# A change to a kernel

A Trainium2 kernel in raw Bass. Each change is traced through the code before it is run; then its result is given, and at the end why.

## The inputs

From the reference program:

~~~python
kernel_name = 'mk_prb_d1_jaxref_r4_1d2902'
_drawn_inputs = setup_inputs
def setup_inputs(seed: int=0):
    np.random.seed(seed)
    _w = jnp.asarray
    def _L0_attn_setup():
        import jax, jax.numpy as jnp
        import numpy as np
        import math
        H = 512
        NH = 16
        HD = H // NH
        THETA = 10000.0
        def rotate_half(x):
            x1, x2 = (x[..., :HD // 2], x[..., HD // 2:])
            return jnp.concatenate((-x2, x1), axis=-1)
        def rope_tables(seq_len, dtype):
            inv_freq = 1.0 / THETA ** (np.arange(0, HD, 2, dtype=np.float32) / HD)
            t = np.arange(seq_len, dtype=np.float32)
            freqs = np.einsum('i,j->ij', t, inv_freq)
            emb = np.concatenate((freqs, freqs), axis=-1)
            return (jnp.asarray(np.cos(emb), dtype), jnp.asarray(np.sin(emb), dtype))
        key = jax.random.key(seed)
        ks = jax.random.split(key, 5)
        B, S = (2, 512)
        scale = 1.0 / math.sqrt(H)
        return {'hidden_states': jax.random.normal(ks[0], (B, S, H), jnp.float32), 'Wq': jax.random.normal(ks[1], (H, H), jnp.float32) * scale, 'Wk': jax.random.normal(ks[2], (H, H), jnp.float32) * scale, 'Wv': jax.random.normal(ks[3], (H, H), jnp.float32) * scale, 'Wo': jax.random.normal(ks[4], (H, H), jnp.float32) * scale}
    _L0_attn_in = _L0_attn_setup()
    def _L0_ffn_setup():
        import jax, jax.numpy as jnp
        import numpy as np
        E = 64
        K = 4
        H = 512
        I = 384
        C = 64
        B, S = (1, 512)
        key = jax.random.key(seed)
        ks = jax.random.split(key, 8)
        sh = 1.0 / np.sqrt(H).astype(np.float32)
        si = 1.0 / np.sqrt(I).astype(np.float32)
        return {'x': jax.random.normal(ks[0], (B, S, H), jnp.float32), 'w_router': jax.random.normal(ks[1], (E, H), jnp.float32) * sh, 'w_gate': jax.random.normal(ks[2], (E, H, I), jnp.float32) * sh, 'w_up': jax.random.normal(ks[3], (E, H, I), jnp.float32) * sh, 'w_down': jax.random.normal(ks[4], (E, I, H), jnp.float32) * si, 'w_sh_gate': jax.random.normal(ks[5], (H, I), jnp.float32) * sh, 'w_sh_up': jax.random.normal(ks[6], (H, I), jnp.float32) * sh, 'w_sh_down': jax.random.normal(ks[7], (I, H), jnp.float32) * si}
    _L0_ffn_in = _L0_ffn_setup()
    _d = {'L0_attn_hidden_states': _L0_attn_in['hidden_states'], 'L0_attn_Wq': _L0_attn_in['Wq'], 'L0_attn_Wk': _L0_attn_in['Wk'], 'L0_attn_Wv': _L0_attn_in['Wv'], 'L0_attn_Wo': _L0_attn_in['Wo'], 'L0_ffn_w_router': _L0_ffn_in['w_router'], 'L0_ffn_w_gate': _L0_ffn_in['w_gate'], 'L0_ffn_w_up': _L0_ffn_in['w_up'], 'L0_ffn_w_down': _L0_ffn_in['w_down'], 'L0_ffn_w_sh_gate': _L0_ffn_in['w_sh_gate'], 'L0_ffn_w_sh_up': _L0_ffn_in['w_sh_up'], 'L0_ffn_w_sh_down': _L0_ffn_in['w_sh_down']}
    _x0 = _d['L0_attn_hidden_states']
    _d['L0_attn_hidden_states'] = jax.random.normal(jax.random.fold_in(jax.random.key(seed), 1), (8, 512, 512), dtype=_x0.dtype)
    del _x0
    return _d
def setup_inputs(seed=0):
    import zlib
    import numpy as np
    out = dict(_drawn_inputs(seed))
    spreads = {}
    factors = {}
    for name, (base, spread) in spreads.items():
        noise = np.random.default_rng([zlib.crc32(name.encode()), seed]).standard_normal(out[name].shape)
        drawn = base * np.exp(spread * noise) if base else spread * noise
        out[name] = jnp.asarray(drawn.astype(out[name].dtype))
    for name, factor in factors.items():
        out[name] = (out[name] * factor).astype(out[name].dtype)
    return out
~~~

## The kernel

This version passes the check below. Parts that the changes do not touch are left out, as marked.

~~~python
from contextlib import ExitStack
import numpy as np
import concourse.bass as bass
from concourse import mybir
ALU = mybir.AluOpType
ACT = mybir.ActivationFunctionType
AX_X = mybir.AxisListType.X
F32 = mybir.dt.float32
F32R = mybir.dt.float32r
BF16 = mybir.dt.bfloat16
U32 = mybir.dt.uint32
START = 1
FIRST = 16
P = 128
B, S, H = 8, 512, 512
NH, HD = 16, 32
E, TOPK, CAP, I = 64, 4, 64, 384
T = B * S
NT = S // P
KC = H // P
IC = I // P
NG = NH * HD // P
GH = NH // NG
PAIRS = E // 2 // B
assert PAIRS == NG
SCALE = HD ** -0.5
EPS = 1e-5
SPLIT = 3 * HD
SHIFT = SPLIT + 2
KOFF = (0, 512, 1024, 896)
PW = 1280
def split_weights(nc, act, dve, stage, parts, loaded, loads, hi_done, lo_done, n, who):
    src = stage[:, 0:parts[0].shape[1] * parts[0].shape[2]].rearrange("p (a b) -> p a b", b=parts[0].shape[2])
    if who == "act":
        act.wait_ge(loaded, loads)
        nc.scalar.activation(parts[0], src, ACT.Copy).then_inc(hi_done, 1)
    else:
        dve.wait_ge(loaded, loads)
        dve.wait_ge(hi_done, n + 1)
        nc.vector.tensor_tensor(parts[1], src, parts[0].bitcast(F32), ALU.subtract).then_inc(lo_done, 1)
def three_products(nc, out, left, right, chunks):
    last = None
    terms = [(c, a, b) for c in chunks for a, b in ((0, 0), (0, 1), (1, 0))]
    for m, (c, a, b) in enumerate(terms):
        last = nc.tensor.matmul(out, left(a, c), right(b, c), start=(m == 0), stop=(m == len(terms) - 1))
    return last
def build(nc, d):
    with ExitStack() as whole:
        def sbw(name, shape, dt=F32):
            return whole.enter_context(nc.sbuf_tensor(name, shape, dt))
        ident = sbw("ident", [P, P])
        w_parts = [sbw(f"w_{'hl'[a]}", [P, 4, KC, H], F32R) for a in range(2)]
        stage_one(nc, d, ident, w_parts)
        stage_two(nc, d, ident, w_parts)
def stage_one(nc, d, ident, w_parts):
    with ExitStack() as ctx:
        def sb(name, shape, dt=F32):
            return ctx.enter_context(nc.sbuf_tensor(name, shape, dt))
        def sem(name):
            return ctx.enter_context(nc.semaphore(name))
        counts = []
        def count(name):
            counts.append(sem(name))
            return counts[-1]
        def banks(name, n):
            return [ctx.enter_context(nc.psum_tensor(f"{name}{j}", [P, 512], F32)) for j in range(n)]
        tp, gt, up, yb = banks("tp", 2), banks("gt", 2), banks("up", 2), banks("yb", 2)
        stage = sb("stage", [P, KC * H])
        sg = [sb(f"sg_{a}", [P, KC, I], F32R) for a in "hl"]
        su = [sb(f"su_{a}", [P, KC, I], F32R) for a in "hl"]
        sd = [sb(f"sd_{a}", [P, IC, H], F32R) for a in "hl"]
        wr = [sb(f"wr_{a}", [P, KC, P], F32R) for a in "hl"]
        x_in = sb("x_in", [P, 2, NT, H])
        xn = sb("xn", [P, NT, H])
        xT = [sb(f"xT_{a}", [P, KC, S], F32R) for a in "hl"]
        h = sb("h", [P, 2, S])
        hT = [sb(f"hT_{a}", [P, IC, S], F32R) for a in "hl"]
        y_out = sb("y_out", [P, 2, H])
        stat = sb("stat", [P, NT, 6])
        mv = sb("mv", [P, NT, 2])
        veps = sb("veps", [P, NT])
        rstd = sb("rstd", [P, NT])
        neg_half = sb("neg_half", [P, NT])
        idle = sb("idle", [P, 1])
        pool_idle = sb("pool_idle", [P, 1])
        lgT = sb("lgT", [P, S])
        lg = sb("lg", [P, NT, E])
        top = sb("top", [P, NT, 8])
# ... lines 89 to 98 left out
        before = sb("before", [P, E])
# ... lines 100 to 102 left out
        ones_b = sb("ones_b", [P, P], BF16)
# ... lines 104 to 109 left out
        entry = sb("entry", [P, 2, NT * TOPK, 2])
        const_in = sem("const_in")
        init_done = sem("init_done")
        w_loaded = sem("w_loaded")
        w_hi, w_lo = sem("w_hi"), sem("w_lo")
        x_loaded = [count(f"x_loaded{u}") for u in range(2)]
        x_free = [count(f"x_free{u}") for u in range(2)]
        dv = count("dv")
        var_ready, rstd_ready, pool_const = count("var_ready"), count("rstd_ready"), sem("pool_const")
        xn_ready, xn_stored = count("xn_ready"), count("xn_stored")
        tp_full, logits_read, rank_read = count("tp_full"), count("logits_read"), count("rank_read")
        xT_hi, xT_lo = count("xT_hi"), count("xT_lo")
        lgT_ready, ex_in, ex_ready = count("lgT_ready"), count("ex_in"), count("ex_ready")
        gu_full = count("gu_full")
        tanh_ready, h_ready, hT_hi, hT_lo = count("tanh_ready"), count("h_ready"), count("hT_hi"), count("hT_lo")
        y_full = count("y_full")
        y_ready, y_stored = count("y_ready"), [count(f"y_stored{u}") for u in range(2)]
        chosen_ready = count("chosen_ready")
        entry_ready, entry_done = count("entry_ready"), [sem(f"entry_done{u}") for u in range(2)]
        xv = d["x"].rearrange("(n t p) c -> n p t c", t=NT, p=P)
        xnv = d["xn_rows"][0:T, :].rearrange("(n t p) c -> n p t c", t=NT, p=P)
        ov = d["out"][0:T, :].rearrange("(n t p) c -> n t p c", t=NT, p=P)
        weights = [(d["sh_gate"].rearrange("(k p) i -> p k i", p=P), sg, I),
                   (d["sh_up"].rearrange("(k p) i -> p k i", p=P), su, I),
                   (d["sh_down"].rearrange("(k p) i -> p k i", p=P), sd, H),
                   (d["wrT2"].rearrange("(k p) i -> p k i", p=P), wr, P)]
        weights += [(d["wT"][j].rearrange("(k p) o -> p k o", p=P), [w[:, j] for w in w_parts], H)
                    for j in range(4)]
        NW = len(weights)
        CONSTS = [(ident, "ident"), (iota_e, "iota_e"), (lower, "lower"), (tok, "tok0"), (spill, "spill0")]
        TP_LOGITS_T, TP_LOGITS, TP_RANK, TP_N = KC, KC + 1, KC + 2, KC + 3
        def tp_use(i, u, k):
            m = TP_N * u + k
            return m % 2, START + 2 * TP_N * i + m + 1
        def tp_released(n, k):
            read, value = [(logits_read, n), (rank_read, n), (xT_lo, KC * n + 1), (xT_lo, KC * n + 2),
                           (xT_lo, KC * n + 3), (xT_lo, KC * n + 4), (lgT_ready, n + 1)][k]
            return read, START + value
        def both(body, eng):
            with eng.Fori(0, B // 2) as i:
                for u in range(2):
                    body(i, u)
        block = ctx.enter_context(nc.Block())
        @block.sync
        def _(sp):
            for s in counts:
                sp.sem_inc(s, START)
            for t, name in CONSTS:
                sp.dma_start(t[:], d[name]).then_inc(const_in, 16)
            sp.dma_start(d["out"][T:T + CAP, :], d["zeros"]).then_inc(init_done, 16)
            for n, (src, parts, width) in enumerate(weights):
                if n:
                    sp.wait_ge(w_hi, n)
                    sp.wait_ge(w_lo, n)
                chunks = src.shape[1]
                sp.dma_start(stage[:, 0:chunks * width].rearrange("p (k n) -> p k n", k=chunks), src)\
                    .then_inc(w_loaded, 16)
            def sequence(i, u):
                n = 2 * i + u
                sp.wait_ge(x_free[u], START + i)
                sp.dma_start(x_in[:, u], xv[bass.ds(n, 1)].rearrange("o p t c -> p (o t) c"))\
                    .then_inc(x_loaded[u], 16)
                sp.wait_ge(xn_ready, START + n + 1)
                sp.dma_start(xnv[bass.ds(n, 1)].rearrange("o p t c -> p (o t) c"), xn[:]).then_inc(xn_stored, 16)
                for t in range(NT):
                    sp.wait_ge(y_ready, START + NT * n + t + 1)
                    sp.dma_start(ov[bass.ds(n, 1), t].rearrange("o p c -> p (o c)"), y_out[:, t % 2])\
                        .then_inc(y_stored[t % 2], 16)
            both(sequence, sp)
            sp.wait_ge(init_done, 16)
            sp.wait_ge(xn_stored, START + 16 * B)
            for u in range(2):
                sp.wait_ge(y_stored[u], START + 16 * B * NT // 2)
        @block.gpsimd
        def _(pool):
            nc.gpsimd.memset(neg_half[:], -0.5).then_inc(pool_const, 1)
            nc.gpsimd.dma_start(d["slots"][0:E * CAP, :], d["slots0"]).then_inc(entry_done[0], FIRST)
            nc.gpsimd.dma_start(d["xn_rows"][T:T + CAP, :], d["zeros"]).then_inc(entry_done[1], FIRST)
            pool.wait_ge(pool_const, 1)
            for u in range(2):
                pool.wait_ge(entry_done[u], FIRST)
            def sequence(i, u):
                n = 2 * i + u
                pool.wait_ge(var_ready, START + n + 1)
                nc.gpsimd.tensor_tensor(rstd[:], veps[:], neg_half[:], ALU.pow).then_inc(rstd_ready, 1)
                pool.wait_ge(entry_ready, START + n + 1)
                nc.gpsimd.tensor_tensor(pool_idle[:], neg_half[:, 0:1], neg_half[:, 1:2], ALU.add)
                for k in range(NT * TOPK):
                    nc.gpsimd.indirect_dma_start(
                        out=d["slots"], out_offset=bass.IndirectOffsetOnAxis(ap=row_u[:, u, k:k + 1], axis=0),
                        in_=entry[:, u, k, :], in_offset=None).then_inc(entry_done[u], 16)
            both(sequence, pool)
            for u in range(2):
                pool.wait_ge(entry_done[u], FIRST + 16 * NT * TOPK * B // 2)
        @block.scalar
        def _(act):
            for n, (src, parts, width) in enumerate(weights):
                split_weights(nc, act, None, stage, [parts[0][:], parts[1][:]], w_loaded, 16 * (n + 1),
                              w_hi, w_lo, n, "act")
            def sequence(i, u):
                n = 2 * i + u
                act.wait_ge(gu_full, START + IC * n)
                for k in range(KC):
                    b, full = tp_use(i, u, k)
                    act.wait_ge(tp_full, full)
                    nc.scalar.activation(xT[0][:, k], tp[b][:], ACT.Copy).then_inc(xT_hi, 1)
                b, full = tp_use(i, u, TP_LOGITS_T)
                act.wait_ge(tp_full, full)
                nc.scalar.activation(lgT[:], tp[b][:], ACT.Copy).then_inc(lgT_ready, 1)
                for c in range(IC):
                    m = IC * u + c
                    act.wait_ge(gu_full, START + 2 * IC * i + m + 1)
                    act.wait_ge(hT_lo, START + 2 * IC * i + max(m - 1, 0))
                    nc.scalar.activation(h[:, m % 2], gt[m % 2][:], ACT.Tanh, scale=0.5).then_inc(tanh_ready, 1)
                    act.wait_ge(h_ready, START + 2 * IC * i + m + 1)
                    if c == 0:
                        act.wait_ge(y_full, START + NT * n)
                    nc.scalar.activation(hT[0][:, c], h[:, m % 2], ACT.Copy).then_inc(hT_hi, 1)
                    if c == 1:
                        act.wait_ge(ex_in, START + n + 1)
                        nc.scalar.activation(ex[:], ex[:], ACT.Exp).then_inc(ex_ready, 1)
            both(sequence, act)
        @block.vector
        def _(dve):
            dve.wait_ge(const_in, 16 * len(CONSTS))
            nc.vector.memset(before[:], 0.0)
            nc.vector.memset(before_b[:], 0.0)
            nc.vector.memset(ones_b[:], 1.0)
            nc.vector.tensor_copy(lower_b[:], lower[:]).then_inc(chosen_ready, 1)
            for n, (src, parts, width) in enumerate(weights):
                split_weights(nc, None, dve, stage, [parts[0][:], parts[1][:]], w_loaded, 16 * (n + 1),
                              w_hi, w_lo, n, "dve")
            CHAIN = 22
            def sequence(i, u):
                n = 2 * i + u
                links = [0]
                def link(ins):
                    links[0] += 1
                    ins.then_inc(dv, 1)
                    dve.wait_ge(dv, START + CHAIN * n + links[0])
                def apart():
                    nc.vector.memset(idle[:], 0.0)
                dve.wait_ge(x_loaded[u], START + 16 * (i + 1))
                for t in range(NT):
                    last = nc.vector.bn_stats(stat[:, t], x_in[:, u, t])
                link(last)
                apart()
                for t in range(NT):
                    last = nc.vector.bn_aggr(mv[:, t], stat[:, t])
                link(last)
                nc.vector.tensor_scalar(veps[:], mv[:, :, 1], EPS, None, ALU.add).then_inc(var_ready, 1)
                dve.wait_ge(rstd_ready, START + n + 1)
                dve.wait_ge(xn_stored, START + 16 * n)
                dve.wait_ge(xT_lo, START + KC * n)
                for t in range(NT):
                    last = nc.vector.tensor_scalar(xn[:, t], x_in[:, u, t], mv[:, t, 0:1], rstd[:, t:t + 1],
                                                   ALU.subtract, ALU.mult)
                last.then_inc(xn_ready, 1)
                for k in range(KC):
                    b, full = tp_use(i, u, k)
                    dve.wait_ge(xT_hi, START + KC * n + k + 1)
                    nc.vector.tensor_tensor(xT[1][:, k], tp[b][:], xT[0][:, k].bitcast(F32), ALU.subtract)\
                        .then_inc(xT_lo, 1)
                def gate(c):
                    m = IC * u + c
                    dve.wait_ge(tanh_ready, START + 2 * IC * i + m + 1)
                    hb = h[:, m % 2]
                    link(nc.vector.scalar_tensor_tensor(out=hb, in0=hb, scalar=1.0, in1=gt[m % 2][:],
                                                        op0=ALU.add, op1=ALU.mult))
                    nc.vector.scalar_tensor_tensor(out=hb, in0=hb, scalar=0.5, in1=up[m % 2][:],
                                                   op0=ALU.mult, op1=ALU.mult)\
                        .then_inc(h_ready, 1)
                    dve.wait_ge(hT_hi, START + 2 * IC * i + m + 1)
                    nc.vector.tensor_tensor(hT[1][:, c], hb, hT[0][:, c].bitcast(F32), ALU.subtract)\
                        .then_inc(hT_lo, 1)
                b, full = tp_use(i, u, TP_LOGITS)
                gate(0)
                dve.wait_ge(tp_full, full)
                link(nc.vector.tensor_copy(lg[:], tp[b][:].rearrange("p (t e) -> p t e", t=NT)[:, :, 0:E]))
                apart()
                for t in range(NT):
                    last = nc.vector.max(top[:, t], lg[:, t])
                link(last)
                apart()
                for t in range(NT):
                    last = nc.vector.max_index(top_i[:, t], top[:, t], lg[:, t])
                last.then_inc(logits_read, 1)
                link(nc.vector.tensor_tensor(ex[:], top[:, :, 0:TOPK], top[:, :, 0:1].to_broadcast([P, NT, TOPK]),
                                             ALU.subtract))
# ... lines 299 to 305 left out
                link(nc.vector.tensor_tensor(pr[:, :, 0:2], oh[:, :, 0:2], oh[:, :, 2:4], ALU.add))
                nc.vector.tensor_tensor(chosen[:], pr[:, :, 0], pr[:, :, 1], ALU.add).then_inc(chosen_ready, 1)
                gate(1)
                dve.wait_ge(ex_ready, START + n + 1)
# ... lines 310 to 313 left out
                                        esum[:].unsqueeze(2).to_broadcast([P, NT, TOPK]), ALU.mult)
                link(nc.vector.tensor_copy(entry[:, u, :, 0].rearrange("p (t j) -> p t j", j=TOPK),
                                           tok[:].unsqueeze(2).to_broadcast([P, NT, TOPK])))
                gate(2)
                for t in range(NT):
                    yu = t % 2
                    dve.wait_ge(y_full, START + NT * n + t + 1)
                    dve.wait_ge(y_stored[yu], START + 16 * (2 * n + t // 2))
                    last = nc.vector.tensor_tensor(y_out[:, yu], yb[yu][:], x_in[:, u, t], ALU.add)\
                        .then_inc(y_ready, 1)
                b, full = tp_use(i, u, TP_RANK)
                dve.wait_ge(tp_full, full)
                rank = tp[b][:, 0:NT * E].rearrange("p (t e) -> p t e", e=E)
                nc.vector.tensor_tensor(pr, oh, rank.unsqueeze(2).to_broadcast([P, NT, TOPK, E]), ALU.mult)\
                    .then_inc(rank_read, 1)
                dve.wait_ge(rank_read, START + n + 1)
                link(nc.vector.reduce_sum(place[:], prod[:], AX_X))
                nc.vector.tensor_scalar(fits[:], place[:], float(CAP), None, ALU.is_lt)
# ... lines 332 to 336 left out
                nc.vector.tensor_copy(row_u[:, u], row[:]).then_inc(entry_ready, 1)
                nc.vector.tensor_scalar(tok[:], tok[:], float(S), None, ALU.add).then_inc(x_free[u], 1)
                nc.vector.tensor_scalar(spill[:], spill[:], float(S * TOPK), None, ALU.add)
                link(nc.vector.tensor_tensor(pr[:, 0:2, 0], chosen[:, 0:2], chosen[:, 2:4], ALU.add))
                link(nc.vector.tensor_tensor(chosen_sum[:], pr[:, 0, 0], pr[:, 1, 0], ALU.add))
                link(nc.vector.tensor_tensor(before[:], before[:], chosen_sum[:], ALU.add))
                link(nc.vector.tensor_copy(before_b[:], before[:]))
                assert links[0] == CHAIN, links[0]
            both(sequence, dve)
        @block.tensor
        def _(pe):
            pe.wait_ge(const_in, 16 * len(CONSTS))
            pe.wait_ge(w_lo, NW)
            pe.wait_ge(chosen_ready, START + 1)
            def sequence(i, u):
                n = 2 * i + u
                pe.wait_ge(xn_ready, START + n + 1)
                for k in range(KC):
                    b, _ = tp_use(i, u, k)
                    pe.wait_ge(*tp_released(n, k))
                    for t in range(NT):
                        last = nc.tensor.transpose(tp[b][:, t * P:(t + 1) * P], xn[:, t, k * P:(k + 1) * P], ident[:])
                    last.then_inc(tp_full, 1)
                pe.wait_ge(xT_lo, START + KC * (n + 1))
                b, _ = tp_use(i, u, TP_LOGITS_T)
                pe.wait_ge(*tp_released(n, TP_LOGITS_T))
                three_products(nc, tp[b][:], lambda a, k: wr[a][:, k], lambda a, k: xT[a][:, k], range(KC))\
                    .then_inc(tp_full, 1)
                for c in range(IC):
                    m = IC * u + c
                    pe.wait_ge(h_ready, START + 2 * IC * i + max(m - 1, 0))
                    for w, bank in ((sg, gt), (su, up)):
                        last = three_products(nc, bank[m % 2][:], lambda a, k: w[a][:, k, c * P:(c + 1) * P],
                                              lambda a, k: xT[a][:, k], range(KC))
                    last.then_inc(gu_full, 1)
                    if c == 0:
                        b, _ = tp_use(i, u, TP_LOGITS)
                        pe.wait_ge(lgT_ready, START + n + 1)
                        pe.wait_ge(*tp_released(n, TP_LOGITS))
                        for t in range(NT):
                            last = nc.tensor.transpose(tp[b][:, t * P:(t + 1) * P], lgT[:, t * P:(t + 1) * P], ident[:])
                        last.then_inc(tp_full, 1)
                last = None
                b, _ = tp_use(i, u, TP_RANK)
                pe.wait_ge(*tp_released(n, TP_RANK))
                pe.wait_ge(chosen_ready, START + n + 2)
                pe.wait_ge(gu_full, START + 2 * IC * i + IC * (u + 1))
                rank = tp[b][:, 0:NT * E]
                nc.tensor.matmul(rank, lower_b[:], chosen[:].rearrange("p t e -> p (t e)"), start=True, stop=False)
                for t in range(NT - 1):
                    later = NT - 1 - t
                    nc.tensor.matmul(tp[b][:, (t + 1) * E:NT * E], ones_b[:],
                                     chosen[:, t:t + 1].to_broadcast([P, later, E]), start=False, stop=False)
                nc.tensor.matmul(rank, ones_b[:], before_b[:].unsqueeze(1).to_broadcast([P, NT, E]),
                                 start=False, stop=True).then_inc(tp_full, 1)
                for t in range(NT):
                    yu = t % 2
                    if t == 0:
                        pe.wait_ge(hT_lo, START + IC * (n + 1))
                    pe.wait_ge(y_ready, START + NT * n + max(t - 1, 0))
                    last = three_products(nc, yb[yu][:], lambda a, c: hT[a][:, c, t * P:(t + 1) * P],
                                          lambda a, c: sd[a][:, c], range(IC))
                    last.then_inc(y_full, 1)
            both(sequence, pe)
def stage_two(nc, d, ident, w_parts):
    with ExitStack() as ctx:
        def sb(name, shape, dt=F32):
            return ctx.enter_context(nc.sbuf_tensor(name, shape, dt))
        def sem(name):
            return ctx.enter_context(nc.semaphore(name))
        counts = []
        def count(name):
            counts.append(sem(name))
            return counts[-1]
        def bank(name):
            return ctx.enter_context(nc.psum_tensor(name, [P, 512], F32))
# ... lines 413 to 421 left out
        parts = sb("parts", [P, 2, NT, GH, SPLIT], F32R)
# ... lines 423 to 444 left out
        pool_idle = sb("pool_idle2", [P, 48])
        idle = sb("idle2", [P, 10 * NG])
# ... lines 447 to 460 left out
        gu_full, tanh_ready, gated, he_ready = count("gu_full2"), count("tanh_ready2"), count("gated"), count("he_ready")
# ... lines 462 to 471 left out
        S_PIECES = s_pieces([P * (t + 1) for t in range(NT)])
        T_PIECES = s_pieces([P * (NT - t) for t in range(NT)])
        EXPS = sum(len(x) for x in T_PIECES)
# ... lines 475 to 477 left out
        def stack_uses(g):
            return [(("stack", g, h, j), (q_ready, k_ready)[j], GH * g + h + 1) for h in range(GH) for j in range(2)]
# ... lines 480 to 492 left out
        RING_N = len(uses)
# ... lines 494 to 497 left out
        def bank_of(*name):
            return ring[number[name] % 4]
        def full(i, *name):
            return ring_full, START + RING_N * i + number[name] + 1
# ... lines 502 to 513 left out
        def _(sp):
            for s in counts:
                sp.sem_inc(s, START)
            sp.dma_start(cos[:], d["cos"]).then_inc(const_in, 16)
            sp.dma_start(sin[:], d["sin"]).then_inc(const_in, 16)
            lists = d["slots"][0:E * CAP, :]
            sp.dma_start(table[:], lists.rearrange("(q p) c -> p q c", p=P)).then_inc(table_in, 16)
            sp.dma_start(table_s[:], lists.rearrange("(e p) c -> p e c", p=CAP)).then_inc(table_in, 16)
            with sp.Fori(0, B) as i:
                def rows(t):
                    if t < 2:
                        sp.wait_ge(ring_full, START + RING_N * i)
                    else:
                        sp.wait_ge(xt_used, START + 3 * i + t - 1)
                    sp.dma_start(xt[t % 2][:], xnv[bass.ds(i, 1), t].rearrange("o p c -> p (o c)"))\
                        .then_inc(xt_in[t % 2], 16)
                def gate_up(g):
                    sp.wait_ge(gu_full, START + PAIRS * i + g)
                    for ab in range(2):
                        for w in range(2):
                            sp.dma_start(wgu[:, w, ab], gv[w][bass.ds(i * 2 * PAIRS + (2 * g + ab), 1)]
                                         .rearrange("e p k i -> p (e k) i")).then_inc(gu_in, 16)
                def down(g):
                    sp.wait_ge(ye_full, START + PAIRS * i + g)
                    for ab in range(2):
                        sp.dma_start(wdn[:, ab], dv_[bass.ds(i * 2 * PAIRS + (2 * g + ab), 1)]
                                     .rearrange("e p k i -> p (e k) i")).then_inc(dn_in, 16)
                rows(0)
                rows(1)
                rows(2)
                rows(3)
                for g in range(NG):
                    gate_up(g)
                    down(g)
        @block.gpsimd
        def _(pool):
# ... lines 550 to 553 left out
            def take_wait():
                n = next(pool_cells)
                nc.gpsimd.tensor_tensor(pool_idle[:, n:n + 1], pool_zero[:, 0:1], pool_zero[:, 1:2], ALU.add)
            pool_cells = iter(range(pool_idle.shape[1]))
            with pool.Fori(0, B) as i:
                NOW = 2 * PAIRS
# ... lines 560 to 631 left out
                def stack(g):
                    for h in range(GH):
                        act.wait_ge(*full(i, "stack", g, h, 0))
                        nc.scalar.activation(stacks[0][0:SPLIT, h], bank_of("stack", g, h, 0)[0:SPLIT, :],
                                             ACT.Copy).then_inc(q_ready, 1)
# ... lines 637 to 645 left out
                def heads_out(g):
                    act.wait_ge(o_ready, START + NG * i + g + 1)
                    nc.scalar.activation(xo[0][:, g], t2[:], ACT.Copy).then_inc(o_hi, 1)
# ... lines 649 to 705 left out
                def stack(g):
                    for h in range(GH):
                        dve.wait_ge(*full(i, "stack", g, h, 1))
                        nc.vector.tensor_copy(stacks[1][0:SPLIT, h], bank_of("stack", g, h, 1)[0:SPLIT, :])\
                            .then_inc(k_ready, 1)
# ... lines 711 to 728 left out
                def expert_out(g):
                    dve.wait_ge(ye_full, START + PAIRS * i + g + 1)
                    dve.wait_ge(added, FIRST + 16 * (12 * i + 2 * g))
                    nc.vector.tensor_scalar(ye[:], eb[:], table[:, bass.ds(i * PAIRS + g, 1), 1], None, ALU.mult)\
                        .then_inc(ye_ready, 1)
# ... lines 734 to 784 left out
                def acquire(*name):
                    pe.wait_ge(*released(i, *name))
                    return bank_of(*name)
# ... lines 788 to 906 left out
_OUT_ROWS = T + CAP
def _constants():
# ... lines 909 to 911 left out
    c["iota_e"] = np.tile(np.arange(E, dtype=np.float32), (P, 1))
# ... lines 913 to 929 left out
def kernel(**inputs):
# ... lines 931 to 944 left out
    d = {k: nc.dram_tensor(f"in_{k}", v.shape, mybir.dt.from_np(v.dtype), kind="ExternalInput").ap()
         for k, v in arrays.items()}
    d["out"] = nc.dram_tensor("out_rows", [_OUT_ROWS, H], F32, kind="ExternalOutput").ap()
    d["xn_rows"] = nc.dram_tensor("xn_rows", [T + CAP, H], F32).ap()
    d["slots"] = nc.dram_tensor("slots", [E * CAP + T * TOPK, 2], F32).ap()
# ... lines 950 to 953 left out
~~~

## The check

Each version is built for the chip and then run in the instruction-level simulator with its race detector on. The run must end, and the outputs must be finite and agree with the reference within bounds. A version can fail by a data race, a semaphore race, a deadlock, NaN or inf, wrong values, a read of memory that it has not written, or a refusal by the build. The simulator fills memory that was never written with NaN and refuses most reads of bytes that still belong to an earlier tile.

## Change 1, to the kernel above

~~~diff
--- before.py
+++ after.py
@@ -29,15 +29,6 @@
 SHIFT = SPLIT + 2
 KOFF = (0, 512, 1024, 896)
 PW = 1280
-def split_weights(nc, act, dve, stage, parts, loaded, loads, hi_done, lo_done, n, who):
-    src = stage[:, 0:parts[0].shape[1] * parts[0].shape[2]].rearrange("p (a b) -> p a b", b=parts[0].shape[2])
-    if who == "act":
-        act.wait_ge(loaded, loads)
-        nc.scalar.activation(parts[0], src, ACT.Copy).then_inc(hi_done, 1)
-    else:
-        dve.wait_ge(loaded, loads)
-        dve.wait_ge(hi_done, n + 1)
-        nc.vector.tensor_tensor(parts[1], src, parts[0].bitcast(F32), ALU.subtract).then_inc(lo_done, 1)
 def three_products(nc, out, left, right, chunks):
     last = None
     terms = [(c, a, b) for c in chunks for a, b in ((0, 0), (0, 1), (1, 0))]
@@ -65,7 +56,7 @@
         def banks(name, n):
             return [ctx.enter_context(nc.psum_tensor(f"{name}{j}", [P, 512], F32)) for j in range(n)]
         tp, gt, up, yb = banks("tp", 2), banks("gt", 2), banks("up", 2), banks("yb", 2)
-        stage = sb("stage", [P, KC * H])
+        stage = sb("stage", [P, 2, KC * H])
         sg = [sb(f"sg_{a}", [P, KC, I], F32R) for a in "hl"]
         su = [sb(f"su_{a}", [P, KC, I], F32R) for a in "hl"]
         sd = [sb(f"sd_{a}", [P, IC, H], F32R) for a in "hl"]
@@ -82,7 +73,7 @@
         rstd = sb("rstd", [P, NT])
         neg_half = sb("neg_half", [P, NT])
         idle = sb("idle", [P, 1])
-        pool_idle = sb("pool_idle", [P, 1])
+        pool_idle = sb("pool_idle", [P, 4])
         lgT = sb("lgT", [P, S])
         lg = sb("lg", [P, NT, E])
         top = sb("top", [P, NT, 8])
@@ -110,8 +101,10 @@
         entry = sb("entry", [P, 2, NT * TOPK, 2])
         const_in = sem("const_in")
         init_done = sem("init_done")
-        w_loaded = sem("w_loaded")
+        w_loaded = [sem(f"w_loaded{j}") for j in range(2)]
         w_hi, w_lo = sem("w_hi"), sem("w_lo")
+        wa_loaded, wa_hi, wa_lo = count("wa_loaded"), count("wa_hi"), count("wa_lo")
+        stats = count("stats")
         x_loaded = [count(f"x_loaded{u}") for u in range(2)]
         x_free = [count(f"x_free{u}") for u in range(2)]
         dv = count("dv")
@@ -129,26 +122,41 @@
         xv = d["x"].rearrange("(n t p) c -> n p t c", t=NT, p=P)
         xnv = d["xn_rows"][0:T, :].rearrange("(n t p) c -> n p t c", t=NT, p=P)
         ov = d["out"][0:T, :].rearrange("(n t p) c -> n t p c", t=NT, p=P)
-        weights = [(d["sh_gate"].rearrange("(k p) i -> p k i", p=P), sg, I),
+        weights = [(d["wrT2"].rearrange("(k p) i -> p k i", p=P), wr, P),
+                   (d["sh_gate"].rearrange("(k p) i -> p k i", p=P), sg, I),
                    (d["sh_up"].rearrange("(k p) i -> p k i", p=P), su, I),
-                   (d["sh_down"].rearrange("(k p) i -> p k i", p=P), sd, H),
-                   (d["wrT2"].rearrange("(k p) i -> p k i", p=P), wr, P)]
-        weights += [(d["wT"][j].rearrange("(k p) o -> p k o", p=P), [w[:, j] for w in w_parts], H)
-                    for j in range(4)]
+                   (d["sh_down"].rearrange("(k p) i -> p k i", p=P), sd, H)]
         NW = len(weights)
+        wTv = d["wT"].rearrange("j (k p) o -> j p k o", p=P)
+        def staged(n):
+            src, _, width = weights[n]
+            k = src.shape[1]
+            return stage[:, n % 2, 0:k * width].rearrange("p (k n) -> p k n", k=k)
         CONSTS = [(ident, "ident"), (iota_e, "iota_e"), (lower, "lower"), (tok, "tok0"), (spill, "spill0")]
         TP_LOGITS_T, TP_LOGITS, TP_RANK, TP_N = KC, KC + 1, KC + 2, KC + 3
         def tp_use(i, u, k):
-            m = TP_N * u + k
-            return m % 2, START + 2 * TP_N * i + m + 1
-        def tp_released(n, k):
-            read, value = [(logits_read, n), (rank_read, n), (xT_lo, KC * n + 1), (xT_lo, KC * n + 2),
-                           (xT_lo, KC * n + 3), (xT_lo, KC * n + 4), (lgT_ready, n + 1)][k]
+            if k < KC:
+                m = k if type(i) is int and i + u == 0 else TP_N * u + k - 1
+            elif k == TP_RANK:
+                m = TP_N * u + TP_N + KC - 1
+            else:
+                m = TP_N * u + k
+            bank = m % 2
+            if k == TP_RANK and type(i) is int and 2 * i + u == B - 1:
+                m -= KC
+            return tp[bank], START + 2 * TP_N * i + m + 1
+        def tp_released(n, k, after=1):
+            if k == TP_RANK and not after:
+                return lgT_ready, START + n + 1
+            read, value = [(lgT_ready, n), (logits_read, n), (xT_lo, KC * n + 1), (xT_lo, KC * n + 2),
+                           (xT_lo, KC * n + KC), (rank_read, n), (xT_lo, KC * (n + 1) + 3)][k]
             return read, START + value
         def both(body, eng):
-            with eng.Fori(0, B // 2) as i:
+            with eng.Fori(0, B // 2 - 1) as i:
                 for u in range(2):
-                    body(i, u)
+                    body(i, u, 2)
+            for u in range(2):
+                body(B // 2 - 1, u, 1 - u)
         block = ctx.enter_context(nc.Block())
         @block.sync
         def _(sp):
@@ -157,24 +165,36 @@
             for t, name in CONSTS:
                 sp.dma_start(t[:], d[name]).then_inc(const_in, 16)
             sp.dma_start(d["out"][T:T + CAP, :], d["zeros"]).then_inc(init_done, 16)
-            for n, (src, parts, width) in enumerate(weights):
-                if n:
-                    sp.wait_ge(w_hi, n)
-                    sp.wait_ge(w_lo, n)
-                chunks = src.shape[1]
-                sp.dma_start(stage[:, 0:chunks * width].rearrange("p (k n) -> p k n", k=chunks), src)\
-                    .then_inc(w_loaded, 16)
-            def sequence(i, u):
-                n = 2 * i + u
+            def load_x(i, u):
                 sp.wait_ge(x_free[u], START + i)
-                sp.dma_start(x_in[:, u], xv[bass.ds(n, 1)].rearrange("o p t c -> p (o t) c"))\
+                sp.dma_start(x_in[:, u], xv[bass.ds(2 * i + u, 1)].rearrange("o p t c -> p (o t) c"))\
                     .then_inc(x_loaded[u], 16)
+            def store_xn(n):
                 sp.wait_ge(xn_ready, START + n + 1)
                 sp.dma_start(xnv[bass.ds(n, 1)].rearrange("o p t c -> p (o t) c"), xn[:]).then_inc(xn_stored, 16)
+            load_x(0, 0)
+            for n, (src, parts, width) in enumerate(weights):
+                if n >= 2:
+                    sp.wait_ge(w_hi, n - 1)
+                    sp.wait_ge(w_lo, n - 1)
+                sp.dma_start(staged(n), src).then_inc(w_loaded[n % 2], 16)
+            load_x(0, 1)
+            store_xn(0)
+            sp.wait_ge(w_lo, NW)
+            def sequence(i, u, after):
+                n = 2 * i + u
+                if u == 0:
+                    sp.wait_ge(wa_lo, START + i)
+                    sp.dma_start(stage[:, 0].rearrange("p (k n) -> p k n", k=KC),
+                                 wTv[bass.ds(i, 1)].rearrange("o p k n -> p (o k) n")).then_inc(wa_loaded, 16)
+                if after:
+                    store_xn(n + 1)
                 for t in range(NT):
                     sp.wait_ge(y_ready, START + NT * n + t + 1)
                     sp.dma_start(ov[bass.ds(n, 1), t].rearrange("o p c -> p (o c)"), y_out[:, t % 2])\
                         .then_inc(y_stored[t % 2], 16)
+                if after == 2:
+                    load_x(i + 1, u)
             both(sequence, sp)
             sp.wait_ge(init_done, 16)
             sp.wait_ge(xn_stored, START + 16 * B)
@@ -188,12 +208,17 @@
             pool.wait_ge(pool_const, 1)
             for u in range(2):
                 pool.wait_ge(entry_done[u], FIRST)
-            def sequence(i, u):
-                n = 2 * i + u
+            def inverse_deviation(n):
                 pool.wait_ge(var_ready, START + n + 1)
                 nc.gpsimd.tensor_tensor(rstd[:], veps[:], neg_half[:], ALU.pow).then_inc(rstd_ready, 1)
+            inverse_deviation(0)
+            def sequence(i, u, after):
+                n = 2 * i + u
+                if after:
+                    inverse_deviation(n + 1)
                 pool.wait_ge(entry_ready, START + n + 1)
-                nc.gpsimd.tensor_tensor(pool_idle[:], neg_half[:, 0:1], neg_half[:, 1:2], ALU.add)
+                cell = u if after == 2 else 2 + u
+                nc.gpsimd.tensor_tensor(pool_idle[:, cell:cell + 1], neg_half[:, 0:1], neg_half[:, 1:2], ALU.add)
                 for k in range(NT * TOPK):
                     nc.gpsimd.indirect_dma_start(
                         out=d["slots"], out_offset=bass.IndirectOffsetOnAxis(ap=row_u[:, u, k:k + 1], axis=0),
@@ -203,19 +228,23 @@
                 pool.wait_ge(entry_done[u], FIRST + 16 * NT * TOPK * B // 2)
         @block.scalar
         def _(act):
-            for n, (src, parts, width) in enumerate(weights):
-                split_weights(nc, act, None, stage, [parts[0][:], parts[1][:]], w_loaded, 16 * (n + 1),
-                              w_hi, w_lo, n, "act")
-            def sequence(i, u):
+            def x_high(i, u):
                 n = 2 * i + u
                 act.wait_ge(gu_full, START + IC * n)
                 for k in range(KC):
                     b, full = tp_use(i, u, k)
                     act.wait_ge(tp_full, full)
-                    nc.scalar.activation(xT[0][:, k], tp[b][:], ACT.Copy).then_inc(xT_hi, 1)
+                    nc.scalar.activation(xT[0][:, k], b[:], ACT.Copy).then_inc(xT_hi, 1)
+            for n, (src, parts, width) in enumerate(weights):
+                act.wait_ge(w_loaded[n % 2], 16 * (n // 2 + 1))
+                nc.scalar.activation(parts[0][:], staged(n), ACT.Copy).then_inc(w_hi, 1)
+                if n == 1:
+                    x_high(0, 0)
+            def sequence(i, u, after):
+                n = 2 * i + u
                 b, full = tp_use(i, u, TP_LOGITS_T)
                 act.wait_ge(tp_full, full)
-                nc.scalar.activation(lgT[:], tp[b][:], ACT.Copy).then_inc(lgT_ready, 1)
+                nc.scalar.activation(lgT[:], b[:], ACT.Copy).then_inc(lgT_ready, 1)
                 for c in range(IC):
                     m = IC * u + c
                     act.wait_ge(gu_full, START + 2 * IC * i + m + 1)
@@ -228,6 +257,12 @@
                     if c == 1:
                         act.wait_ge(ex_in, START + n + 1)
                         nc.scalar.activation(ex[:], ex[:], ACT.Exp).then_inc(ex_ready, 1)
+                if after:
+                    x_high(i + u, 1 - u)
+                if u == 0:
+                    act.wait_ge(wa_loaded, START + 16 * (i + 1))
+                    nc.scalar.activation(w_parts[0][:, bass.ds(i, 1)].rearrange("p o k n -> p (o k n)"), stage[:, 0],
+                                         ACT.Copy).then_inc(wa_hi, 1)
             both(sequence, act)
         @block.vector
         def _(dve):
@@ -236,40 +271,52 @@
             nc.vector.memset(before_b[:], 0.0)
             nc.vector.memset(ones_b[:], 1.0)
             nc.vector.tensor_copy(lower_b[:], lower[:]).then_inc(chosen_ready, 1)
+            def link(ins, sem, value):
+                ins.then_inc(sem, 1)
+                dve.wait_ge(sem, START + value)
+            def apart():
+                nc.vector.memset(idle[:], 0.0)
+            def normalize(i, u):
+                n = 2 * i + u
+                dve.wait_ge(x_loaded[u], START + 16 * (i + 1))
+                apart()
+                for t in range(NT):
+                    last = nc.vector.bn_stats(stat[:, t], x_in[:, u, t])
+                link(last, stats, 2 * n + 1)
+                apart()
+                for t in range(NT):
+                    last = nc.vector.bn_aggr(mv[:, t], stat[:, t])
+                link(last, stats, 2 * n + 2)
+                nc.vector.tensor_scalar(veps[:], mv[:, :, 1], EPS, None, ALU.add).then_inc(var_ready, 1)
+                dve.wait_ge(xn_stored, START + 16 * n)
+                dve.wait_ge(xT_lo, START + KC * n)
+                dve.wait_ge(rstd_ready, START + n + 1)
+                for t in range(NT):
+                    last = nc.vector.tensor_scalar(xn[:, t], x_in[:, u, t], mv[:, t, 0:1], rstd[:, t:t + 1],
+                                                   ALU.subtract, ALU.mult)
+                last.then_inc(xn_ready, 1)
+            def x_low(i, u, chunks=range(KC)):
+                n = 2 * i + u
+                for k in chunks:
+                    b, full = tp_use(i, u, k)
+                    dve.wait_ge(xT_hi, START + KC * n + k + 1)
+                    nc.vector.tensor_tensor(xT[1][:, k], b[:], xT[0][:, k].bitcast(F32), ALU.subtract)\
+                        .then_inc(xT_lo, 1)
+            normalize(0, 0)
             for n, (src, parts, width) in enumerate(weights):
-                split_weights(nc, None, dve, stage, [parts[0][:], parts[1][:]], w_loaded, 16 * (n + 1),
-                              w_hi, w_lo, n, "dve")
-            CHAIN = 22
-            def sequence(i, u):
+                dve.wait_ge(w_hi, n + 1)
+                nc.vector.tensor_tensor(parts[1][:], staged(n), parts[0][:].bitcast(F32), ALU.subtract)\
+                    .then_inc(w_lo, 1)
+                if n == 1:
+                    x_low(0, 0)
+            CHAIN = 20
+            straight = link
+            def sequence(i, u, after):
                 n = 2 * i + u
                 links = [0]
                 def link(ins):
                     links[0] += 1
-                    ins.then_inc(dv, 1)
-                    dve.wait_ge(dv, START + CHAIN * n + links[0])
-                def apart():
-                    nc.vector.memset(idle[:], 0.0)
-                dve.wait_ge(x_loaded[u], START + 16 * (i + 1))
-                for t in range(NT):
-                    last = nc.vector.bn_stats(stat[:, t], x_in[:, u, t])
-                link(last)
-                apart()
-                for t in range(NT):
-                    last = nc.vector.bn_aggr(mv[:, t], stat[:, t])
-                link(last)
-                nc.vector.tensor_scalar(veps[:], mv[:, :, 1], EPS, None, ALU.add).then_inc(var_ready, 1)
-                dve.wait_ge(rstd_ready, START + n + 1)
-                dve.wait_ge(xn_stored, START + 16 * n)
-                dve.wait_ge(xT_lo, START + KC * n)
-                for t in range(NT):
-                    last = nc.vector.tensor_scalar(xn[:, t], x_in[:, u, t], mv[:, t, 0:1], rstd[:, t:t + 1],
-                                                   ALU.subtract, ALU.mult)
-                last.then_inc(xn_ready, 1)
-                for k in range(KC):
-                    b, full = tp_use(i, u, k)
-                    dve.wait_ge(xT_hi, START + KC * n + k + 1)
-                    nc.vector.tensor_tensor(xT[1][:, k], tp[b][:], xT[0][:, k].bitcast(F32), ALU.subtract)\
-                        .then_inc(xT_lo, 1)
+                    straight(ins, dv, CHAIN * n + links[0])
                 def gate(c):
                     m = IC * u + c
                     dve.wait_ge(tanh_ready, START + 2 * IC * i + m + 1)
@@ -285,7 +332,7 @@
                 b, full = tp_use(i, u, TP_LOGITS)
                 gate(0)
                 dve.wait_ge(tp_full, full)
-                link(nc.vector.tensor_copy(lg[:], tp[b][:].rearrange("p (t e) -> p t e", t=NT)[:, :, 0:E]))
+                link(nc.vector.tensor_copy(lg[:], b[:].rearrange("p (t e) -> p t e", t=NT)[:, :, 0:E]))
                 apart()
                 for t in range(NT):
                     last = nc.vector.max(top[:, t], lg[:, t])
@@ -314,16 +361,20 @@
                                         esum[:].unsqueeze(2).to_broadcast([P, NT, TOPK]), ALU.mult)
                 link(nc.vector.tensor_copy(entry[:, u, :, 0].rearrange("p (t j) -> p t j", j=TOPK),
                                            tok[:].unsqueeze(2).to_broadcast([P, NT, TOPK])))
+                if after:
+                    normalize(i + u, 1 - u)
                 gate(2)
                 for t in range(NT):
+                    if after and t % 2 == 0:
+                        x_low(i + u, 1 - u, (t, t + 1))
                     yu = t % 2
                     dve.wait_ge(y_full, START + NT * n + t + 1)
                     dve.wait_ge(y_stored[yu], START + 16 * (2 * n + t // 2))
-                    last = nc.vector.tensor_tensor(y_out[:, yu], yb[yu][:], x_in[:, u, t], ALU.add)\
+                    nc.vector.tensor_tensor(y_out[:, yu], yb[yu][:], x_in[:, u, t], ALU.add)\
                         .then_inc(y_ready, 1)
                 b, full = tp_use(i, u, TP_RANK)
                 dve.wait_ge(tp_full, full)
-                rank = tp[b][:, 0:NT * E].rearrange("p (t e) -> p t e", e=E)
+                rank = b[:, 0:NT * E].rearrange("p (t e) -> p t e", e=E)
                 nc.vector.tensor_tensor(pr, oh, rank.unsqueeze(2).to_broadcast([P, NT, TOPK, E]), ALU.mult)\
                     .then_inc(rank_read, 1)
                 dve.wait_ge(rank_read, START + n + 1)
@@ -341,29 +392,37 @@
                 link(nc.vector.tensor_tensor(chosen_sum[:], pr[:, 0, 0], pr[:, 1, 0], ALU.add))
                 link(nc.vector.tensor_tensor(before[:], before[:], chosen_sum[:], ALU.add))
                 link(nc.vector.tensor_copy(before_b[:], before[:]))
+                if u == 0:
+                    dve.wait_ge(wa_hi, START + i + 1)
+                    wa = [w[:, bass.ds(i, 1)].rearrange("p o k n -> p (o k n)") for w in w_parts]
+                    nc.vector.tensor_tensor(wa[1], stage[:, 0], wa[0].bitcast(F32), ALU.subtract).then_inc(wa_lo, 1)
                 assert links[0] == CHAIN, links[0]
             both(sequence, dve)
         @block.tensor
         def _(pe):
             pe.wait_ge(const_in, 16 * len(CONSTS))
-            pe.wait_ge(w_lo, NW)
             pe.wait_ge(chosen_ready, START + 1)
-            def sequence(i, u):
+            def turn_x(i, u, chunks=range(KC)):
                 n = 2 * i + u
                 pe.wait_ge(xn_ready, START + n + 1)
-                for k in range(KC):
+                for k in chunks:
                     b, _ = tp_use(i, u, k)
                     pe.wait_ge(*tp_released(n, k))
                     for t in range(NT):
-                        last = nc.tensor.transpose(tp[b][:, t * P:(t + 1) * P], xn[:, t, k * P:(k + 1) * P], ident[:])
+                        last = nc.tensor.transpose(b[:, t * P:(t + 1) * P], xn[:, t, k * P:(k + 1) * P], ident[:])
                     last.then_inc(tp_full, 1)
+            turn_x(0, 0)
+            def sequence(i, u, after):
+                n = 2 * i + u
                 pe.wait_ge(xT_lo, START + KC * (n + 1))
                 b, _ = tp_use(i, u, TP_LOGITS_T)
+                pe.wait_ge(w_lo, 1)
                 pe.wait_ge(*tp_released(n, TP_LOGITS_T))
-                three_products(nc, tp[b][:], lambda a, k: wr[a][:, k], lambda a, k: xT[a][:, k], range(KC))\
+                three_products(nc, b[:], lambda a, k: wr[a][:, k], lambda a, k: xT[a][:, k], range(KC))\
                     .then_inc(tp_full, 1)
                 for c in range(IC):
                     m = IC * u + c
+                    pe.wait_ge(w_lo, 3)
                     pe.wait_ge(h_ready, START + 2 * IC * i + max(m - 1, 0))
                     for w, bank in ((sg, gt), (su, up)):
                         last = three_products(nc, bank[m % 2][:], lambda a, k: w[a][:, k, c * P:(c + 1) * P],
@@ -374,29 +433,42 @@
                         pe.wait_ge(lgT_ready, START + n + 1)
                         pe.wait_ge(*tp_released(n, TP_LOGITS))
                         for t in range(NT):
-                            last = nc.tensor.transpose(tp[b][:, t * P:(t + 1) * P], lgT[:, t * P:(t + 1) * P], ident[:])
+                            last = nc.tensor.transpose(b[:, t * P:(t + 1) * P], lgT[:, t * P:(t + 1) * P], ident[:])
                         last.then_inc(tp_full, 1)
-                last = None
+                if after:
+                    turn_x(i + u, 1 - u, (0, 1))
+                def down(t, chunks):
+                    yu = t % 2
+                    for m, (c, p, q) in enumerate((c, p, q) for c in chunks for p, q in ((0, 0), (0, 1), (1, 0))):
+                        last = nc.tensor.matmul(yb[yu][:], hT[p][:, c, t * P:(t + 1) * P], sd[q][:, c],
+                                                start=(c == 0 and m == 0), stop=(c == IC - 1 and m % 3 == 2))
+                    if chunks[-1] == IC - 1:
+                        last.then_inc(y_full, 1)
+                pe.wait_ge(w_lo, NW)
+                pe.wait_ge(y_ready, START + NT * n)
+                pe.wait_ge(hT_lo, START + IC * (n + 1) - 1)
+                down(0, range(IC - 1))
+                down(1, range(IC - 1))
+                pe.wait_ge(hT_lo, START + IC * (n + 1))
+                down(0, [IC - 1])
+                down(1, [IC - 1])
+                pe.wait_ge(y_ready, START + NT * n + 1)
+                down(2, range(IC))
+                if after:
+                    turn_x(i + u, 1 - u, (2, 3))
+                pe.wait_ge(y_ready, START + NT * n + 2)
+                down(3, range(IC))
                 b, _ = tp_use(i, u, TP_RANK)
-                pe.wait_ge(*tp_released(n, TP_RANK))
+                pe.wait_ge(*tp_released(n, TP_RANK, after))
                 pe.wait_ge(chosen_ready, START + n + 2)
-                pe.wait_ge(gu_full, START + 2 * IC * i + IC * (u + 1))
-                rank = tp[b][:, 0:NT * E]
+                rank = b[:, 0:NT * E]
                 nc.tensor.matmul(rank, lower_b[:], chosen[:].rearrange("p t e -> p (t e)"), start=True, stop=False)
                 for t in range(NT - 1):
                     later = NT - 1 - t
-                    nc.tensor.matmul(tp[b][:, (t + 1) * E:NT * E], ones_b[:],
+                    nc.tensor.matmul(b[:, (t + 1) * E:NT * E], ones_b[:],
                                      chosen[:, t:t + 1].to_broadcast([P, later, E]), start=False, stop=False)
                 nc.tensor.matmul(rank, ones_b[:], before_b[:].unsqueeze(1).to_broadcast([P, NT, E]),
                                  start=False, stop=True).then_inc(tp_full, 1)
-                for t in range(NT):
-                    yu = t % 2
-                    if t == 0:
-                        pe.wait_ge(hT_lo, START + IC * (n + 1))
-                    pe.wait_ge(y_ready, START + NT * n + max(t - 1, 0))
-                    last = three_products(nc, yb[yu][:], lambda a, c: hT[a][:, c, t * P:(t + 1) * P],
-                                          lambda a, c: sd[a][:, c], range(IC))
-                    last.then_inc(y_full, 1)
             both(sequence, pe)
 def stage_two(nc, d, ident, w_parts):
     with ExitStack() as ctx:
~~~

### Trace

1. The hunks, in order.
 - `split_weights` is removed.
 - `stage` becomes `[P, 2, KC*H]` and `pool_idle` becomes `[P, 4]`.
 - `w_loaded` is split by parity. `wa_*` and `stats` are new counts.
 - `weights` is reordered to wr, sg, su, sd (NW = 4). wT is loaded inside the sequence, one matrix per pair.
 - `tp_use` and `tp_released` are renumbered. `both` runs 3 trips and then two unrolled bodies.
 - SP, Pool, ACT, DVE and PE each do item n+1's normalization and transposes inside item n.
 - The down product is split, and rank moves after it.

2. tp numbering on PE. The prologue uses m = 0..3, fulls 1..4.
 - Item 0: logits_T m=4, logits m=5, X0..X3 of item 1 at 7+k-1 = 6..9, rank 0+7+4-1 = 10.
 - Item 1: m = 11 and 12, then X of item 2 as `(i+1, 0)` with m = -1..2, meaning 14i+13..16, then rank 17.
 - Next trip: logits_T is 14+4 = 18. The sequence is gapless, and -1 % 2 = 1 keeps the parity.
 - Item 7: logits_T 42+11, logits 42+12, no X, rank in bank 17 % 2 = 1 with m = 13, full 56, which is the next number.
 - `type(i) is int and i + u == 0` holds only for the prologue; the unrolled bodies have i = 3. The counts agree.

3. Does every tp bank get released by its previous user (two uses earlier)?
 - X0(n): logits_T(n-1), `lgT_ready` n. X1: logits(n-1), `logits_read` n.
 - X2 and X3: `xT_lo` 4n+1 and 4n+2.
 - logits_T(n): X3(n), 4n+4. logits(n): rank(n-1), `rank_read` n.
 - For n = 0, logits follows X3 in bank 1, covered by the earlier `xT_lo` 4 wait.
 - rank(n): X2(n+1), 4(n+1)+3. The last rank shares bank 1 with logits_T(7), and `lgT_ready` 8 covers it.
 ACT and DVE never share a bank at once: DVE waits for `xT_hi` k+1, and ACT's k+2 needs PE's rewrite after lo k. The removed `gu_full` wait before rank guarded PE's own order; each foreign reader of the bank is covered above.

4. Prologue: can it lock?
 - SP loads x(0), w0, w1, then w2 after `w_hi`/`w_lo` 1 and w3 after 2.
 - DVE normalizes item 0 (Pool raises `rstd_ready`), then does lo 0 and 1, then `x_low`.
 - ACT does hi 0 and 1, then `x_high`. PE needs `xn_ready` 1 and `xT_lo` 1 and 2 for k = 2 and 3, and `x_low` yields these one by one.
 It moves. Early increments cannot precede START: DVE and PE wait on `const_in`, ACT on `w_loaded`, and Pool's first counter use waits on `var_ready`; SP issues the START increments before those DMAs.

5. Weights. wr needs `w_lo` 1; su is number 3, so gate/up waits 3; sd waits 4. Those are the waits PE makes. Each parity semaphore has one DMA in flight: w2 follows `w_lo` 1, and w3 follows 2. DVE reads `stage` with only a `w_hi` wait, but ACT raised it after waiting for the load.

6. wT. `stage[:, 0]` is overwritten after `w_lo` 4, then after `wa_lo` START+i. ACT waits START+16(i+1), and DVE waits `wa_hi` i+1. Trips i = 0..2 plus unrolled 3 give all four matrices before stage two. The sliced operands are `[P, 2048]` on both sides.

7. Middle item n = 2 (i = 1, u = 0), as a cycle check.
 - DVE `normalize(1, 1)` waits x_loaded[1] 32, loaded by SP at the end of item 1; `xn_stored` 48, from store_xn(2) in item 1; `xT_lo` 12; and `rstd_ready` 4, from Pool's item 2 before its entry wait.
 - PE's gate/up c = 2 does not need the normalization. Then `turn_x` (0, 1) takes `xn_ready` 4.
 - DVE gate(2) gives `hT_lo`. `x_low` (0, 1) needs ACT's `x_high`, which follows ACT's c = 2.
 - PE down 0 and 1 give `y_full`. DVE t = 0 gives `y_ready` 4n+1, PE down(2) runs, and X2 and X3 need `xT_lo` 13 and 14, already raised.
 - DVE at t = 2 reads X2 and X3; PE down(3) needs `y_ready` 4n+2, which t = 1 raised. Rank then needs `xT_lo` 15. No cycle.

8. Are xT, xn and lgT overwritten early? `x_high(n+1)` waits `gu_full` 3(n+1), after all gate/up and logits products of n. The same wait covers lgT, because its transposes precede the c = 1 products, and the Trainium skill's TensorE page states that matmuls complete in program order. xn(n+1) keeps its bytes until X3, since `normalize(n+2)` waits `xT_lo` 4(n+2).

9. Down accumulation. `down(0, range(2))` starts only at c = 0, m = 0. `down(0, [2])` has start False and stop at m = 2. In range(3), stop falls at m = 8. Down 0 and 1 are open together, but in yb[0] and yb[1]; the skill's PSUM page limits the clearing by a first matmul to its own bank. `y_ready` 4n frees both banks. hT is rewritten only after `y_full` 4(n+1).

10. x_in. `load_x(i+1, u)` waits `x_free[u]` START+i+1, raised after the residual adds of item n. `after == 2` limits loads to items 2..7; with the two early ones, eight in all. `store_xn` runs for 0..7, matching the final 16·B.

11. DVE bookkeeping. Two links move to `stats` with values 2n+1 and 2n+2, so CHAIN 22-2 = 20. `straight` binds the outer `link` before the inner one shadows it. The memset of `idle` in `normalize` follows links that waited for the earlier `idle` writes.

12. Pool scratch. Cell u repeats across trips with a rstd → DVE → `entry_ready` chain between. The unrolled items use cells 2 and 3, so item 7, which has no deviation step before it, meets no earlier write. The wait protecting `row_u` and `entry` lies in left-out lines that the diff does not alter.

13. Space. `stage` grows by 8 KiB. The large buffers (w_parts 64, stage 16, shared and router weights 40, x_in 16, xn 8, xT 16, h 4, hT 12, y_out 4, lg and lgT 3) come to about 183 KiB. With the two 4 KiB one-hot arrays and small items this is near 195, against about 208 usable by the skill's SBUF page. The left-out lines prevent an exact total.

14. Nothing printed fails. The riskiest new access is the last rank product written into logits_T's bank without an intervening X; `return lgT_ready, START + n + 1` closes it. The remaining risk lies in the left-out lines and in the register-offset operands. The forecast is a pass.

Verdict before the run: it passes the check (chance of passing: 87 in 100).

### Result

The version passed the check.

## Why change 1 passed

A near version failed with a semaphore race:

~~~text
SemaphoreRace: Activation (I-484) waits for semaphore $102 w_loaded >= 16, which can be met by SP (I-92) (incremented it to 16) and also by SP (I-93) (incremented it to 32): on hardware the wait may pass after either.
~~~

From that version to this one:

~~~diff
--- before.py
+++ after.py
@@ -74,5 +74,5 @@
         neg_half = sb("neg_half", [P, NT])
         idle = sb("idle", [P, 1])
-        pool_idle = sb("pool_idle", [P, 1])
+        pool_idle = sb("pool_idle", [P, 4])
         lgT = sb("lgT", [P, S])
         lg = sb("lg", [P, NT, E])
@@ -102,5 +102,5 @@
         const_in = sem("const_in")
         init_done = sem("init_done")
-        w_loaded = sem("w_loaded")
+        w_loaded = [sem(f"w_loaded{j}") for j in range(2)]
         w_hi, w_lo = sem("w_hi"), sem("w_lo")
         wa_loaded, wa_hi, wa_lo = count("wa_loaded"), count("wa_hi"), count("wa_lo")
@@ -178,5 +178,5 @@
                     sp.wait_ge(w_hi, n - 1)
                     sp.wait_ge(w_lo, n - 1)
-                sp.dma_start(staged(n), src).then_inc(w_loaded, 16)
+                sp.dma_start(staged(n), src).then_inc(w_loaded[n % 2], 16)
             load_x(0, 1)
             store_xn(0)
@@ -218,5 +218,6 @@
                     inverse_deviation(n + 1)
                 pool.wait_ge(entry_ready, START + n + 1)
-                nc.gpsimd.tensor_tensor(pool_idle[:], neg_half[:, 0:1], neg_half[:, 1:2], ALU.add)
+                cell = u if after == 2 else 2 + u
+                nc.gpsimd.tensor_tensor(pool_idle[:, cell:cell + 1], neg_half[:, 0:1], neg_half[:, 1:2], ALU.add)
                 for k in range(NT * TOPK):
                     nc.gpsimd.indirect_dma_start(
@@ -236,5 +237,5 @@
                     nc.scalar.activation(xT[0][:, k], b[:], ACT.Copy).then_inc(xT_hi, 1)
             for n, (src, parts, width) in enumerate(weights):
-                act.wait_ge(w_loaded, 16 * (n + 1))
+                act.wait_ge(w_loaded[n % 2], 16 * (n // 2 + 1))
                 nc.scalar.activation(parts[0][:], staged(n), ACT.Copy).then_inc(w_hi, 1)
                 if n == 1:
~~~

The place where the near version broke was the weight prologue. The passing kernel before the change loaded one stage buffer, and every load after the first waited for `w_hi` and `w_lo` to reach `n`. Only one load could be in flight, so a single `w_loaded` was safe.

The change issues loads 0 and 1 back to back, because the waits now stand under `if n >= 2:`. In the near version both loads incremented the one `w_loaded`, and ACT waited for `16 * (n + 1)`. The message names this: the wait for `w_loaded >= 16` can be met by SP I-92 or by SP I-93.

The rule comes from the message. The Trainium skill's DMA page gives the same rule: up to 16 engines finish independently, so two DMAs in flight on one semaphore can fill each other's count.

The passing version uses `.then_inc(w_loaded[n % 2], 16)` and `act.wait_ge(w_loaded[n % 2], 16 * (n // 2 + 1))`. Load 2 returns to semaphore 0 only after `w_hi` and `w_lo` reach 1, and load 3 to semaphore 1 only after they reach 2. DVE needs no load wait of its own, because `w_hi` at `n + 1` follows ACT's wait.

The near version also wrote one shared `pool_idle` column. No message covers that, and its effect on its own was not run.

The trace in hindsight. The forecast was right. Step 5 decided it: "Each parity semaphore has one DMA in flight: w2 follows `w_lo` 1, and w3 follows 2". The near version had the same two waits; what it lacked was the semaphore per parity.

The recount gives rank full 56 for item 7, `xT_lo` 13, 14 and 15 in the middle trip, CHAIN 22-2 = 20, and 183 KiB for the listed buffers.

Step 12 left the protection of `row_u` and `entry` to lines left out, and step 13 took the two one-hot arrays without printed declarations. The pass settles both doubts for the build and the simulator, along with the register-offset operands of step 14. It settles nothing about the chip.

To carry over. When a change double-buffers DMA loads, count how many loads can be in flight per semaphore before any consumer wait gates them; with two in flight and a wait that counts only one of them, check that each slot has its own semaphore and its own per-slot threshold.
